# A change to a kernel

A Trainium2 kernel in Tile for eight cores. Each change is traced through the code before it is run; then its result is given, and at the end why.

## The inputs

From the reference program:

~~~python
kernel_name = 'mk_conv_preact_d2_conv_nchw512_9f81dd'
~~~

The reference program's inputs, by name, type and shape, before any split over the cores:

~~~text
x: bfloat16 [8, 512, 64, 64]
L0_conv_Wq: bfloat16 [512, 512]
L0_conv_bq: bfloat16 [512]
L0_conv_Wk: bfloat16 [512, 512]
L0_conv_bk: bfloat16 [512]
L0_conv_Wv: bfloat16 [512, 512]
L0_conv_bv: bfloat16 [512]
L1_conv_norm_g: bfloat16 [512]
L1_conv_norm_b: bfloat16 [512]
L1_conv_in_proj_w: bfloat16 [512, 128]
L1_conv_conv_w: bfloat16 [256, 4]
L1_conv_conv_b: bfloat16 [256]
L1_conv_x_proj_w: bfloat16 [40, 256]
L1_conv_dt_proj_w: bfloat16 [256, 8]
L1_conv_dt_proj_b: bfloat16 [256]
L1_conv_A_log: bfloat16 [256, 16]
L1_conv_D_param: bfloat16 [256]
L1_conv_out_proj_w: bfloat16 [128, 256]
L1_conv_proj_w: bfloat16 [512, 512]
L1_conv_proj_b: bfloat16 [512]
L1_conv_skip_scale: bfloat16 [1]
~~~

## The kernel

This version passes the check below. Parts that the changes do not touch are left out, as marked.

~~~python
from contextlib import ExitStack
import concourse.bass as bass
import concourse.tile as tile
from concourse import mybir
from concourse.libnrt import PhysicalAddress, get_dma_mask_from_physical
from concourse.replica_groups import logical_to_physical_core_id
F = mybir.ActivationFunctionType
ALU = mybir.AluOpType
AX = mybir.AxisListType
f32 = mybir.dt.float32
bf = mybir.dt.bfloat16
ET = mybir.EngineType
N_CORES = 8
C = 512
NC4 = 4
L = 4096
TM = 1024
NBLK = L // TM
STEPS = []
for _b in range(NBLK):
    for _c in range(NC4):
        if (_b, _c) in ((0, 0), (NBLK - 1, NC4 - 1)):
            STEPS += [(_b, _c, 0, 512), (_b, _c, 512, 512)]
        else:
            STEPS.append((_b, _c, 0, TM))
NK = len(STEPS)
FIN = [(b, 0, TM) for b in range(NBLK - 1)] + [(NBLK - 1, 0, 512), (NBLK - 1, 512, 512)]
NFIN = len(FIN)
DH = 2
S = 16
CS = [2, 4, 6, 12]
NCS = len(CS)
GROUPS = [list(range(N_CORES))]
def input_shard_spec():
    return {"x": (("core_a", "core_b", "hbm"), None, None, None)}
def kernel(tc: tile.TileContext, ins: dict, outs: list) -> None:
    nc = tc.nc
    out = outs[0]
    with ExitStack() as ctx:
        ctx.enter_context(nc.allow_low_precision(reason="bf16 operands, fp32 accumulation"))
        ctx.enter_context(nc.allow_non_contiguous_dma(reason="small parameter columns"))
        _body(nc, tc, ins, out, ctx)
def _body(nc, tc, ins, out, ctx):
    const = ctx.enter_context(tc.tile_pool(name="const", bufs=1))
    dram = ctx.enter_context(tc.tile_pool(name="dram", bufs=1, space=bass.MemoryType.DRAM))
    psm = ctx.enter_context(tc.tile_pool(name="psm", bufs=2, space=bass.MemoryType.PSUM))
    every = [
        dram.tile([N_CORES, 128, NC4 * FIN[b][2]], bf, name=f"every{b}", tag=f"every{b}") for b in range(NFIN)
    ]
    cc = ctx.enter_context(
        tc.collective(replica_groups=GROUPS, shared_outs=[e[:] for e in every], sems=NFIN + 1, alternate_barrier_sems=True)
    )
    ctx.enter_context(tc.manual_schedule())
    def P1(shape, dt, name):
        return const.tile(shape, dt, name=name, tag=name)
    def misc():
        return psm.tile([128, 512], f32, name="m", tag="m")
    pro = ctx.enter_context(ExitStack())
    prs = pro.enter_context(tc.tile_pool(name="pro", bufs=1))
    prp = pro.enter_context(tc.tile_pool(name="prp", bufs=1, space=bass.MemoryType.PSUM))
    def Q(shape, dt, name):
        return prs.tile(shape, dt, name=name, tag=name)
    x_sb = Q([128, NC4, L], bf, "x_sb")
    x0 = P1([128, NC4, 512], bf, "x0")
    xin = ins["x"].rearrange("o (c p) h w -> p (o c) (h w)", p=128)
    for c in range(NC4):
        nc.sync.dma_start(out=x_sb[:, c], in_=xin[:, c])
    pid = nc.sync.partition_id()
    wq = Q([128, 4, 512], bf, "wq")
    wk = Q([128, 4, 512], bf, "wk")
    wv = Q([128, 4, 512], bf, "wv")
    ipw = Q([128, 4, 128], bf, "ipw")
    for t_, k_ in ((wq, "L0_conv_Wq"), (wk, "L0_conv_Wk")):
        nc.sync.dma_start(out=t_[:], in_=ins[k_].rearrange("(n p) k -> p n k", p=128))
    bq_b = P1([128, 4], bf, "bq_b")
    nc.sync.dma_start(out=bq_b[:], in_=ins["L0_conv_bq"].rearrange("(n p) -> p n", p=128))
    nc.sync.dma_start(out=wv[:], in_=ins["L0_conv_Wv"].rearrange("(n p) k -> p n k", p=128))
    nc.sync.dma_start(out=ipw[:], in_=ins["L1_conv_in_proj_w"].rearrange("(n p) k -> p n k", p=128))
    xpw = Q([40, 256], bf, "xpw")
    nc.sync.dma_start(out=xpw[:], in_=ins["L1_conv_x_proj_w"][:, :])
    dpw = Q([128, 2, 8], bf, "dpw")
    nc.sync.dma_start(out=dpw[:], in_=ins["L1_conv_dt_proj_w"].rearrange("(n p) k -> p n k", p=128))
    opw = Q([128, 256], bf, "opw")
    nc.sync.dma_start(out=opw[:], in_=ins["L1_conv_out_proj_w"][:, :])
    ident = P1([128, 128], bf, "ident")
    nc.gpsimd.memset(ident[:], 0.0)
    nc.gpsimd.affine_select(
        out=ident[:], in_=ident[:], compare_op=ALU.not_equal, fill=1.0,
        base=0, pattern=[[-1, 128]], channel_multiplier=1,
    )
    grp = P1([128, 128], f32, "grp")
    nc.gpsimd.memset(grp[:], 1.0 / (16.0 * L))
    g3 = grp[:].rearrange("p (a b) -> p a b", b=16)
    nc.gpsimd.affine_select(
        out=g3, in_=g3, compare_op=ALU.is_ge, fill=0.0,
        base=0, pattern=[[-16, 8], [0, 16]], channel_multiplier=1,
    )
    nc.gpsimd.affine_select(
        out=g3, in_=g3, compare_op=ALU.is_ge, fill=0.0,
        base=15, pattern=[[16, 8], [0, 16]], channel_multiplier=-1,
    )
    ones_c = P1([128, 128], bf, "ones_c")
    nc.vector.memset(ones_c[:], 1.0 / C)
    dummy = P1([128, 1], f32, "dummy")
    nc.vector.memset(dummy[:], 1.0)
    ztile = Q([128, 1024], bf, "ztile")
    nc.gpsimd.memset(ztile[:], 0.0)
    def col(name, n, src):
        raw = P1([128, n], bf, name + "_r")
        nc.sync.dma_start(out=raw[:], in_=src.rearrange("(n p) -> p n", p=128))
        o = P1([128, n], f32, name)
        return o, raw
    cols = {}
    for nm, n, k_ in (
        ("bv16", 4, "L0_conv_bv"), ("norm_g", 4, "L1_conv_norm_g"), ("norm_b", 4, "L1_conv_norm_b"),
        ("conv_b", 2, "L1_conv_conv_b"), ("dt_b", 2, "L1_conv_dt_proj_b"), ("dparam", 2, "L1_conv_D_param"),
        ("proj_b", 4, "L1_conv_proj_b"),
    ):
        cols[nm] = col(nm, n, ins[k_])
    conv_wr = P1([128, 2, 4], bf, "conv_wr")
    nc.sync.dma_start(out=conv_wr[:], in_=ins["L1_conv_conv_w"].rearrange("(n p) k -> p n k", p=128))
    alog = P1([128, 2, S], bf, "alog")
    nc.sync.dma_start(out=alog[:], in_=ins["L1_conv_A_log"].rearrange("(n p) k -> p n k", p=128))
    skip_r = P1([128, 1], bf, "skip_r")
    nc.sync.dma_start(out=skip_r[:], in_=ins["L1_conv_skip_scale"].rearrange("(a b) -> a b", b=1).broadcast_to([128, 1]))
    nc.sync.dma_start(out=x0[:], in_=xin[:, :, 0:512])
    dgb = []
    for i in range(2):
        d = dram.tile([4, 128, 128 * S], bf, name=f"dgb{i}", tag=f"dgb{i}")
        for tt in range(4):
            nc.sync.dma_start(
                out=d[tt].rearrange("p (a f) -> p a f", a=2), in_=ztile[:].unsqueeze(1).broadcast_to([128, 2, 1024])
            )
        dgb.append(d)
    norm_g, norm_b, conv_b, dt_b, dparam, proj_b, bv16 = (
        cols[k_][0] for k_ in ("norm_g", "norm_b", "conv_b", "dt_b", "dparam", "proj_b", "bv16")
    )
    conv_w = P1([128, 2, 4], f32, "conv_w")
    skip_f = P1([128, 1], f32, "skip_f")
    A_neg = P1([128, 2, S], f32, "A_neg")
    skI = P1([128, 128], bf, "skI")
    dI = P1([128, 2, 128], bf, "dI")
    w_xi = P1([128, 4, 2, 128], bf, "w_xi")
    w_z = P1([128, 2, 128], bf, "w_z")
    w_xpA = P1([128, 2, 24], bf, "w_xpA")
    w_xpB = P1([128, 2, S + NCS], bf, "w_xpB")
    w_dt = P1([8, 256], bf, "w_dt")
    w_o = P1([128, 2, 128], bf, "w_o")
    w_p = P1([128, 4, 512], bf, "w_p")
    bias_o = P1([128, 4], f32, "bias_o")
    o_bf = P1([128, 4, 256], bf, "o_bf")
    r2 = P1([128, 4], f32, "r2")
    q2 = P1([128, 4], f32, "q2")
    nc.gpsimd.tensor_scalar(bv16[:], cols["bv16"][1][:], 16.0, None, ALU.mult)
    for nm in ("norm_g", "norm_b", "conv_b", "dt_b", "dparam", "proj_b"):
# ... lines 156 to 167 left out
    def wtp(dst, src, rows, eng):
        ps = prp.tile([128, 1024], bf, name="wt", tag="wt", bufs=2)
        w = src[0].shape[0]
        for i, s_ in enumerate(src):
            nc.tensor.transpose(ps[:rows, i * w : (i + 1) * w], s_, ident[:w, :w])
        p = ps[:rows, : len(src) * w]
        if eng == "a":
            nc.scalar.copy(dst, p)
        else:
            nc.vector.tensor_copy(dst, p)
# ... lines 178 to 180 left out
    xavp = [prp.tile([128, 2, 256], f32, name=f"xav{i}", tag=f"xav{i}", bufs=1) for i in range(2)]
    xsp = prp.tile([128, 2, 256], f32, name="xsp", tag="xsp", bufs=1)
    def xav_mm(c):
        v = x_sb[:, c].rearrange("p (a i w j) -> p a i w j", a=16, i=4, w=16)
        o = xavp[c // 2][:, c % 2].rearrange("p (a w) -> p a w", w=16)
        for i in range(4):
            for j in range(4):
                nc.tensor.matmul(o, ident[:], v[:, :, i, :, j], start=(i == 0 and j == 0), stop=(i == 3 and j == 3))
    def xs_mm(c):
        v = x_sb[:, c].rearrange("p (n k) -> p n k", k=16)
        for k in range(16):
            nc.tensor.matmul(xsp[:, c - 2], ident[:], v[:, :, k], start=(k == 0), stop=(k == 15))
    st3 = Q([128, 2], f32, "st3")
    HL = L // 2
# ... lines 195 to 212 left out
    def group_norm_coeffs(stats, r, q, nm):
        ps = misc()
        nc.tensor.matmul(ps[:, 0:8], grp[:], stats[:].rearrange("p c k -> p (c k)"), start=True, stop=True)
        mv = Q([128, 4, 2], f32, "mv" + nm)
        nc.vector.tensor_copy(mv[:].rearrange("p c k -> p (c k)"), ps[:, 0:8])
        va = Q([128, 4], f32, "va" + nm)
        nc.vector.tensor_tensor(va[:], mv[:, :, 0], mv[:, :, 0], ALU.mult)
        nc.vector.tensor_tensor(va[:], mv[:, :, 1], va[:], ALU.subtract)
        nc.vector.tensor_scalar(va[:], va[:], 0.0, 1e-5, ALU.max, ALU.add)
        nc.scalar.activation(r[:], va[:], F.Abs_reciprocal_sqrt)
        nc.vector.scalar_tensor_tensor(q[:], mv[:, :, 0], -1.0, r[:], ALU.mult, ALU.mult)
# ... lines 224 to 230 left out
    G = Q([128, 4, 512], bf, "G")
    for ci in range(4):
        ps = misc()
# ... lines 234 to 237 left out
    ps = misc()
# ... lines 239 to 246 left out
    RT = Q([128, 4, 256], bf, "RT")
    for ci in range(4):
        ps = misc()
# ... lines 250 to 257 left out
    V = Q([128, 2, 512], bf, "V")
    AT = Q([128, 2, 256], bf, "AT")
# ... lines 260 to 264 left out
        ps = misc()
# ... lines 266 to 280 left out
    for m in range(2):
        ps = prp.tile([128, 512], f32, name="wt", tag="wt", bufs=2)
# ... lines 283 to 297 left out
        ps = misc()
# ... lines 299 to 309 left out
    for h in range(2):
        ps = prp.tile([128, 1024], bf, name="wt", tag="wt", bufs=2)
# ... lines 312 to 321 left out
class _Act:
    FREE = (F.Identity, F.Copy, F.Square)
    def __init__(self, nc):
        self.nc, self.t, self.table = nc, 0.0, None
    def cost(self, out, func):
        n = 1
        for s_ in out.shape[1:]:
            n *= s_
        c = 0.19 + n * 0.00084
        if func not in self.FREE and func != self.table:
            c += 1.28
        return c
    def activation(self, out, in_, func, **kw):
        self.t += self.cost(out, func)
        if func not in self.FREE:
            self.table = func
        return self.nc.scalar.activation(out, in_, func, **kw)
    def copy(self, out, in_):
        self.t += self.cost(out, F.Copy)
        return self.nc.scalar.copy(out, in_)
def _main(nc, tc, ctx, out, g):
    sc = _Act(nc)
    x0, xin, ident, ones_c, dummy = g["x0"], g["xin"], g["ident"], g["ones_c"], g["dummy"]
    norm_g, norm_b, conv_b, dt_b = g["norm_g"], g["norm_b"], g["conv_b"], g["dt_b"]
    A_neg, skI, dI = g["A_neg"], g["skI"], g["dI"]
    w_xi, w_z, w_xpA, w_xpB, w_dt, w_o, w_p = (g[k] for k in ("w_xi", "w_z", "w_xpA", "w_xpB", "w_dt", "w_o", "w_p"))
    bias_o, o_bf, r2, q2, psm, const = (g[k] for k in ("bias_o", "o_bf", "r2", "q2", "psm", "const"))
    every, cc, pid, dgb = g["every"], g["cc"], g["pid"], g["dgb"]
    UN = DH * S
    NU = NK * UN
    DA_BUFS = 7
    Y_LAG = 4
    CB_AHEAD = 3
    work = ctx.enter_context(tc.tile_pool(name="work", bufs=2))
    psu = ctx.enter_context(tc.tile_pool(name="psu", bufs=2, space=bass.MemoryType.PSUM))
    psy = ctx.enter_context(tc.tile_pool(name="psy", bufs=1, space=bass.MemoryType.PSUM))
    drs = ctx.enter_context(tc.tile_pool(name="drs", bufs=2, space=bass.MemoryType.DRAM))
    def misc():
        return psm.tile([128, 512], f32, name="m", tag="m")
    def miscb():
        return psm.tile([128, 1024], bf, name="mb", tag="m")
    def W(shape, dt, tag, bufs=2):
        return work.tile(shape, dt, name=tag, tag=tag, bufs=bufs)
    negI = const.tile([128, 128], bf, name="negI", tag="negI")
    nc.gpsimd.tensor_scalar(negI[:], ident[:], -1.0, None, ALU.mult)
    hstate = const.tile([128, NC4 * UN], bf, name="hstate", tag="hstate")
    dga, dgc = [], []
    rs, bo, proj_b, ins = g["rs"], g["bo"], g["proj_b"], g["ins"]
    pbox = W([128, NC4 * TM], bf, "ym", 1)
    pw = pbox[:, 0:2048].rearrange("p (n k) -> p n k", k=512)
    g_row, b_row, jb = (pbox[:, 2048 + i * 512 : 2560 + i * 512] for i in range(3))
    xbox1 = W([128, NC4, TM], bf, "xr", 1)
    pg = xbox1[:, :, 512:1024]
    nc.sync.dma_start(out=pw, in_=ins["L1_conv_proj_w"].rearrange("(n p) k -> p n k", p=128))
    nc.sync.dma_start(out=g_row, in_=ins["L1_conv_norm_g"].rearrange("(a b) -> a b", a=1).broadcast_to([128, 512]))
    nc.sync.dma_start(out=b_row, in_=ins["L1_conv_norm_b"].rearrange("(a b) -> a b", a=1).broadcast_to([128, 512]))
    def fold_proj():
        for oi in range(4):
            nc.vector.scalar_tensor_tensor(pg[:, oi], pw[:, oi], 1.0, g_row, ALU.mult, ALU.mult, accum_out=rs[:, oi : oi + 1])
        for oi in range(4):
            nc.vector.scalar_tensor_tensor(jb, pw[:, oi], 1.0, b_row, ALU.mult, ALU.mult, accum_out=bo[:, oi : oi + 1])
        nc.vector.tensor_tensor(bias_o[:], bo[:], proj_b[:], ALU.add)
        nc.vector.tensor_scalar(rs[:], rs[:], 1.0 / C, None, ALU.mult)
        for oi in range(4):
            nc.vector.tensor_scalar(pg[:, oi], pg[:, oi], rs[:, oi : oi + 1], None, ALU.subtract)
    wps = {}
    def wp_p(j):
        ps = wps[j] = miscb()
        for i in range(4):
            nc.tensor.transpose(ps[:, i * 128 : (i + 1) * 128], pg[:, i, j * 128 : (j + 1) * 128], ident[:])
    def wp_a(j):
        sc.copy(w_p[:, j], wps.pop(j)[:, :512])
    zbox = W([128, 8, 64, NCS], bf, "dgC")
    ztile = zbox[:].rearrange("p t i s -> p (t i s)")[:, :TM]
    nc.gpsimd.memset(ztile, 0.0)
    for i in range(2):
        dga.append(g["dram"].tile([8, 128, 64 * S], bf, name=f"dga{i}", tag=f"dga{i}"))
        dgc.append(g["dram"].tile([8, 128, 64 * NCS], bf, name=f"dgc{i}", tag=f"dgc{i}"))
    def dga_zero(i, q):
        nc.sync.dma_start(
            out=dga[i][2 * q : 2 * q + 2].rearrange("t p f -> p t f"), in_=ztile.unsqueeze(1).broadcast_to([128, 2, TM])
        )
    def dgc_zero(i, q):
        nc.sync.dma_start(
            out=dgc[i][4 * q : 4 * q + 4].rearrange("t p f -> p t f"),
            in_=ztile[:, : 64 * NCS].unsqueeze(1).broadcast_to([128, 4, 64 * NCS]),
        )
    HS = [slice(j * 512, (j + 1) * 512) for j in range(2)]
    hooks = {}
    def at(n, f, *a):
        hooks.setdefault(n, []).append((f, a))
    def run_now(seq):
        for _, f, a in sorted(seq, key=lambda e: e[0]):
            f(*a)
    xn_t, st, ymt = {}, {}, {}
    soft = set()
    def stats_tasks(src, off, TL, need_mu, base, t_sq, add, first=False, b=None):
        nj = TL // 512
        b = {} if b is None else b
        HS = [slice(off + j * 512, off + (j + 1) * 512) for j in range(nj)]
        def sq(j):
            s = W([128, NC4, 512], bf, "t4", 1)
            if first:
                for c in range(NC4):
                    nc.vector.tensor_tensor(s[:, c], src()[:, c, HS[j]], src()[:, c, HS[j]], ALU.mult)
            else:
                sc.activation(s[:], src()[:, :, HS[j]], F.Square)
            b["sq"] = s
        def pm(j):
            p = misc()
            for c in range(NC4):
                nc.tensor.matmul(p[:], ones_c[:], src()[:, c, HS[j]], start=(c == 0), stop=(c == 3))
            b["pm"] = p
        def m2(j):
            if "va" not in b:
                b["va"] = W([128, TM], f32, "va", 1)
                b["rstd"] = W([128, TM], bf, "rstd", 1)
                if need_mu:
                    b["mu"] = W([128, TM], bf, "mu", 1)
            sc.activation(b["va"][:, HS[j]], b["pm"][:], F.Square)
            if need_mu:
                sc.copy(b["mu"][:, HS[j]], b["pm"][:])
        def pq(j):
            p = misc()
            for c in range(NC4):
                nc.tensor.matmul(p[:], ones_c[:], b["sq"][:, c], start=(c == 0), stop=(c == 3))
            b["pq"] = p
        def va(j):
            v = b["va"][:, HS[j]]
            nc.vector.scalar_tensor_tensor(v, b["pq"][:], 1e-5, v, ALU.add, ALU.subtract)
        def rsq():
            sc.activation(b["rstd"][:, off : off + TL], b["va"][:, off : off + TL], F.Abs_reciprocal_sqrt)
            if first == 2:
                sc.activation(dummy[:], dummy[:], F.Silu)
        for j in range(nj):
            t = base[j] if isinstance(base, tuple) else base + 2 * j
            add(t, sq, j)
            add(t, pm, j)
            add(t + 1, m2, j)
            add(t + 1, pq, j)
            add(t + (2 if first else 3), va, j)
        add(max(t_sq, t + (3 if first else 4)), rsq)
        return b
    def ln_in_tasks(blk, off, TL, box, t_h, t_st, t_sq, t_nm, add, first=0, add_rest=None, rest=None, spread=False):
        t0 = TM * blk + off
        nj = TL // 512
        xs = slice(off, off + TL)
        HS = [slice(off + j * 512, off + (j + 1) * 512) for j in range(nj)]
        def xload():
            if blk == 0:
                box["x", off] = xbox1
                nc.sync.dma_start(out=xbox1[:, :, 0:TL], in_=xin[:, :, t0 : t0 + TL])
                return
            box["x", off] = W([128, NC4, TL], bf, "xr", 1)
            nc.sync.dma_start(out=box["x", off][:], in_=xin[:, :, t0 : t0 + TL])
        if t0 == 0:
            box["x", off] = x0
        else:
            add(t_h - 4, xload)
        def hp(c, j):
            if "hb" not in box:
                box["hb"] = W([128, NC4, TM], bf, "hb", 1)
            ps = misc()
            a = t0 + j * 512
            nc.tensor.matmul(ps[:], ident[:], box["x", off][:, c, j * 512 : j * 512 + 512], start=True, stop=False)
            ob = o_bf[:, c, a // 16 : a // 16 + 32].unsqueeze(2).broadcast_to([128, 32, 16])
            nc.tensor.matmul(ps[:].rearrange("p (a b) -> p a b", b=16), ident[:], ob, start=False, stop=True)
            box[c, j] = ps
        def ha(c, j):
            sc.activation(box["hb"][:, c, HS[j]], box.pop((c, j))[:], F.Identity, bias=q2[:, c : c + 1], scale=r2[:, c : c + 1])
        for c in range(NC4):
            for j in range(nj):
                t = t_h + ((8, 14, 9, 15, 12, 16, 13, 17)[c * nj + j] if spread else c)
                add(t, hp, c, j)
            for j in range(nj):
                t = t_h + ((8, 14, 9, 15, 12, 16, 13, 17)[c * nj + j] if spread else c)
                add(t + 1, ha, c, j)
        b = stats_tasks(lambda: box["hb"], off, TL, True, t_st, t_sq, add, first, b=box)
        def norm(c):
            if off == 0:
# ... lines 502 to 506 left out
            d = box["hb"][:, c, xs]
            if spread and c == 0:
                nc.vector.tensor_tensor(b["mu"][:, xs], b["mu"][:, xs], b["rstd"][:, xs], ALU.mult)
            if not spread:
                nc.vector.tensor_tensor(d, d, b["mu"][:, xs], ALU.subtract)
            nc.vector.tensor_tensor(d, d, b["rstd"][:, xs], ALU.mult)
        def xnp(c, j):
            ps = box["n", c, j] = misc()
            nc.tensor.matmul(ps[:], ident[:], box["hb"][:, c, HS[j]], start=True, stop=False)
            nc.tensor.matmul(ps[:], negI[:], b["mu"][:, HS[j]], start=False, stop=True)
        def xnq(c, j):
            o = 3 + off + j * 512
            sc.activation(
                xn_t[blk, c][:, o : o + 512], box.pop(("n", c, j))[:], F.Identity,
                bias=norm_b[:, c : c + 1], scale=norm_g[:, c : c + 1],
            )
        def xna(c):
            sc.activation(
                xn_t[blk, c][:, 3 + off : 3 + off + TL], box["hb"][:, c, xs], F.Identity,
                bias=norm_b[:, c : c + 1], scale=norm_g[:, c : c + 1],
            )
        for c in range(NC4):
            ad, t = (add, t_nm) if c == 0 or add_rest is None else (add_rest, 0)
            dl = rest[c] if rest and c else (0, 10, 25, 33)[c] if spread else c
            ad(t + dl, norm, c)
            if spread:
                for j in range(nj):
                    ad(t + dl + 1 + j, xnp, c, j)
                    ad(t + dl + 2 + j, xnq, c, j)
            else:
                ad(t + dl + 1, xna, c)
    def stage_a_tasks(k, w, add):
        blk, c, off, TL = STEPS[k]
        cur = STEPS[k - 1][3] if k else 512
        nj = TL // 512
        wide = TL == 512
        NT = 4 if wide else 8
        dg = (dgb if wide else dga)[k % 2]
        d = {}
        st[k] = d
        ps_ = {}
        def alloc():
            d["xc"] = W([128, DH, TL], bf, "xc")
            d["zs"] = W([128, DH, TL], bf, "zs")
            d["dt"] = W([128, DH, TL], bf, "dt")
            d["dtxT"] = W([128, NT, 256], bf, "dtxT")
            d["diag"] = W([128, NT, 128 if wide else 64, S], bf, "diag")
            if not wide:
                d["dgC"] = W([128, NT, 64, NCS], bf, "dgC")
            d["cd"] = drs.tile([S, TL], bf, name="cd", tag="cd", bufs=2)
            d["xn"] = xn_t[blk, c]
        def s1p(h, j, z):
            ps = misc()
            xn = d["xn"]
            if z:
                nc.tensor.matmul(ps[:], w_z[:, h], xn[:, off + 3 + j * 512 : off + 515 + j * 512], start=True, stop=True)
            else:
                for tap in range(4):
                    nc.tensor.matmul(ps[:], w_xi[:, tap, h], xn[:, off + tap + j * 512 : off + tap + j * 512 + 512], start=(tap == 0), stop=(tap == 3))
            ps_[h, j, z] = ps
        def s1a(h, j, z):
            ps = ps_.pop((h, j, z))
            if z:
                sc.activation(d["zs"][:, h, HS[j]], ps[:], F.Silu)
            else:
                sc.activation(d["xc"][:, h, HS[j]], ps[:], F.Silu, bias=conv_b[:, h : h + 1])
        order = [(h, j, zz) for j in range(nj) for h in range(DH) for zz in range(2)]
        if k == 0:
            order = [(h, 0, zz) for zz in range(2) for h in range(DH)]
        no = len(order)
        add(w, alloc)
        add(w, s1p, *order[0])
        add(w, s1p, *order[1])
        nw = no // 2
        if k == 0:
            add(w + 1, s1a, *order[0])
            add(w + 1, s1a, *order[1])
            add(w + 1.6, s1p, *order[2])
            add(w + 1.7, s1p, *order[3])
            add(w + 1.8, s1a, *order[2])
            add(w + 2, s1a, *order[3])
        else:
            for i, o in enumerate(order):
                add(w + 1 + i // 2, s1a, *o)
                if i + 2 < no:
                    add(w + 1 + i // 2, s1p, *order[i + 2])
        def rp(j):
            if j == 0:
                d["rows"] = W([24, TL], bf, "rows", 1)
            ps = misc()
            for h in range(DH):
                nc.tensor.matmul(ps[:24], w_xpA[:, h], d["xc"][:, h, HS[j]], start=(h == 0), stop=(h == 1))
            ps_["r", j] = ps
        def ra(j):
            sc.copy(d["rows"][:, HS[j]], ps_.pop(("r", j))[:24])
        def cdd():
            nc.sync.dma_start(out=d["cd"][:], in_=d["rows"][8:24])
        def bp():
            ps = misc()
            SW = S if wide else S + NCS
            for tt in range(NT):
                for q in range(1 if wide else 2):
                    if wide:
                        sl, o = slice(tt * 128, tt * 128 + 128), ps[:, tt * SW : (tt + 1) * SW]
                    else:
                        sl, o = slice(q * 512 + tt * 64, q * 512 + tt * 64 + 64), ps[q * 64 : q * 64 + 64, tt * SW : (tt + 1) * SW]
                    for h in range(DH):
                        nc.tensor.matmul(o, d["xc"][:, h, sl], w_xpB[:, h, 0:SW], start=(h == 0), stop=(h == 1))
            ps_["b"] = ps
        def ba():
            SW = S if wide else S + NCS
            d["bT"] = W([128, NT, SW], bf, "bT", 1)
            sc.copy(d["bT"][:].rearrange("p t s -> p (t s)"), ps_.pop("b")[:, : NT * SW])
        def dgw():
            P = 128 if wide else 64
            for q in range(128 // P):
                v = dg[:, q * P : (q + 1) * P, 0:S]
                ap = [list(a) for a in v.ap]
                dst = bass.AP(v.tensor, v.offset, [[P * S + S, P], ap[0], [1, S]])
                nc.sync.dma_start(out=dst, in_=d["bT"][q * P : (q + 1) * P, :, 0:S])
                if not wide:
                    v = dgc[k % 2][:, q * P : (q + 1) * P, 0:NCS]
                    ap = [list(a) for a in v.ap]
                    dst = bass.AP(v.tensor, v.offset, [[P * NCS + NCS, P], ap[0], [1, NCS]])
                    nc.sync.dma_start(out=dst, in_=d["bT"][q * P : (q + 1) * P, :, S:])
        def dgcr():
            nc.sync.dma_start(
                out=d["dgC"][:].rearrange("p t i s -> p t (i s)"), in_=dgc[k % 2][:].rearrange("t p f -> p t f")
            )
        def dgr(tt):
            nc.sync.dma_start(out=d["diag"][:, tt], in_=dg[tt].rearrange("p (i s) -> p i s", s=S))
        def dgx(tt, eng):
            eng.tensor_tensor(
                d["diag"][:, tt], ident[:].unsqueeze(2).broadcast_to([128, 128, S]),
                d["bT"][:, tt].unsqueeze(1).broadcast_to([128, 128, S]), ALU.mult,
            )
        w2 = w + nw + 1
        if k == 0:
            w2 = w + 1.5
            add(w2, rp, 0)
            add(w2 + 0.15, ra, 0)
            add(w2 + 0.4, bp)
            add(w2 + 0.6, ba)
            add(w2 + 0.6, cdd)
            add(w2 + 0.6, dgw)
            add(w2 + 2.1, dgx, 2, nc.gpsimd)
            add(w2 + 2.1, dgx, 0, nc.vector)
            add(w2 + 2.2, dgr, 3)
        else:
            for j in range(nj):
                add(w2, rp, j)
                add(w2 + 1, ra, j)
            add(w2 + 1, bp)
            add(w2 + 2, ba)
            add(w2 + 2, cdd)
            add(w2 + 3, dgw)
            for tt in range(NT):
                add(w2 + 5 + tt, dgr, tt)
            if not wide:
                add(w2 + 9, dgcr)
        def dp(h, j):
            ps = misc()
            nc.tensor.matmul(ps[:], w_dt[:, h * 128 : (h + 1) * 128], d["rows"][0:8, HS[j]], start=True, stop=True)
            ps_["d", h, j] = ps
        def da(h, j):
            sc.activation(d["dt"][:, h, HS[j]], ps_.pop(("d", h, j))[:], F.Softplus, bias=dt_b[:, h : h + 1])
        w3 = w2 + (3 if cur == 512 else 5)
        if k == 0:
            add(w3 + 2, lambda: sc.activation(dummy[:], dummy[:], F.Exp))
            add(w3 + 5.1, dgx, 1, nc.vector)
        od = [(h, j) for h in range(DH) for j in range(nj)]
        add(w3, dp, *od[0])
        add(w3, dp, *od[1])
        for o in od[:2]:
            add(w3 + 1, da, *o)
        for o in od[2:]:
            add(w3 + 2, dp, *o)
        for o in od[2:]:
            add(w3 + 2, da, *o)
        pe_ = nc.gpsimd if cur == 1024 else nc.vector
        def dx():
            d["dtx"] = W([128, DH, TL], bf, "t4", 1)
            for h in range(DH):
                pe_.tensor_tensor(d["dtx"][:, h], d["dt"][:, h], d["xc"][:, h], ALU.mult)
        def a0c():
            d["dt0"] = W([128, DH], f32, "dt0", 2)
            nc.gpsimd.tensor_copy(d["dt0"][:], d["dt"][:, :, 0])
        def a0e():
            d["a0"] = W([128, DH, S], f32, "a0", 2)
            for h in range(DH):
                sc.activation(d["a0"][:, h], A_neg[:, h], F.Exp, scale=d["dt0"][:, h : h + 1])
        def a0m(h):
            d["c0", h] = W([128, S], bf, f"c0{h}", 2)
            nc.gpsimd.tensor_tensor(
                d["c0", h][:], d["a0"][:, h], hstate[:, c * UN + h * S : c * UN + (h + 1) * S], ALU.mult
            )
        if blk > 0 or off > 0:
            add(w3 + 3, a0c)
            add(w3 + 5, a0e)
            add(w3 + 6, a0m, 0)
            add(k * UN + 4 if off > 0 else w3 + 6, a0m, 1)
        def tpp(tg):
            ps = miscb()
            for i in range(4):
                tt = tg * 4 + i
                for h in range(DH):
                    o = slice(i * 256 + h * 128, i * 256 + h * 128 + 128)
                    if wide:
# ... lines 715 to 720 left out
        def tpa(tg):
            sc.copy(d["dtxT"][:, tg * 4 : tg * 4 + 4].rearrange("p t d -> p (t d)"), ps_.pop(("t", tg))[:])
# ... lines 723 to 729 left out
    def info(n):
        k, i = divmod(n, UN)
        h, s = divmod(i, S)
        return k, i, h, s, STEPS[k][3]
    def cont(k):
        return STEPS[k][0] > 0 or STEPS[k][2] > 0
    def exp_u(n):
        k, i, h, s, TL = info(n)
        t = W([128, TM], f32, "dA", DA_BUFS)
        sc.activation(t[:, :TL], st[k]["dt"][:, h], F.Exp, scale=A_neg[:, h, s : s + 1])
        dA[n] = t
    def cb_u(n):
        k, i, h, s, TL = info(n)
        t = W([128, TM], bf, "cb", 5)
        nc.sync.dma_start(out=t[:, :TL], in_=st[k]["cd"][s : s + 1, :].broadcast_to([128, TL]))
        cb[n] = t
    def mm_u(n):
        k, i, h, s, TL = info(n)
        d = st[k]
        t = psu.tile([128, TM], f32, name="u", tag="u")
        hs = slice(h * 128, (h + 1) * 128)
        if TL == 512:
            for tt in range(4):
                f0 = tt == 0 and cont(k)
                nc.tensor.matmul(t[:, tt * 128 : tt * 128 + 128], d["dtxT"][:, tt, hs], d["diag"][:, tt, :, s], start=True, stop=not f0)
                if f0:
                    nc.tensor.matmul(t[:, 0:1], ident[:], d["c0", h][:, s : s + 1], start=False, stop=True)
        else:
            for tt in range(8):
                for q in range(2):
                    r = slice(q * 64, q * 64 + 64)
                    o = q * 512 + tt * 64
                    f0 = o == 0 and cont(k)
                    nc.tensor.matmul(t[:, o : o + 64], d["dtxT"][r, tt, hs], d["diag"][r, tt, :, s], start=True, stop=not f0)
                    if f0:
                        nc.tensor.matmul(t[:, 0:1], ident[:], d["c0", h][:, s : s + 1], start=False, stop=True)
        u[n] = t
    def scan_u(n):
        k, i, h, s, TL = info(n)
        t = W([128, TM], bf, "hh", 5)
        nc.vector.tensor_tensor_scan(t[:, :TL], dA.pop(n)[:, :TL], u.pop(n)[:, :TL], 0.0, ALU.mult, ALU.add)
        hh[n] = t
    def is_c(n):
        k, i, h, s, TL = info(n)
        skip = {0: (12, 18, 20, 22, 28), 1: (12, 22, 28), 2: (4, 12, 20, 22, 28), 3: (12, 22, 28)}[STEPS[k][1]]
        return TL == 1024 and s in CS and i not in skip
    def tp_c(n):
        ps = miscb()
        for tt in range(8):
            for q in range(2):
                sl = hh[n][:, q * 512 + tt * 64 : q * 512 + tt * 64 + 64]
                nc.tensor.transpose(ps[q * 64 : q * 64 + 64, tt * 128 : tt * 128 + 128], sl, ident[:])
        cps[n] = ps
    def cp_c(n):
        t = W([128, 8, 128], bf, "hT", 2)
        sc.copy(t[:].rearrange("p t d -> p (t d)"), cps.pop(n)[:])
        z[n] = t
    def z_u(n):
        k, i, h, s, TL = info(n)
        blk, c, off, _ = STEPS[k]
        if not is_c(n):
            t = W([128, TM], bf, "z", 6)
            e = nc.vector if n in (NU - 6, NU - 4, NU - 2, NU - 1) else nc.gpsimd
            e.tensor_tensor(t[:, :TL], hh[n][:, :TL], cb.pop(n)[:, :TL], ALU.mult)
            z[n] = t
        if blk * TM + off + TL < L:
            idx = c * UN + i
            nc.sync.dma_start(out=hstate[:, idx : idx + 1], in_=hh[n][:, TL - 1 : TL])
    def y_u(n):
        k, i, h, s, TL = info(n)
        if s == 0:
            ybox[0] = psy.tile([128, TM], f32, name="y", tag="y")
        y = ybox[0]
        zz = z.pop(n)
# ... lines 804 to 814 left out
    def ycopy(k, h):
        TL = STEPS[k][3]
        if h == 0:
            st[k]["yg"] = W([128, DH, TL], bf, "yg", 1)
        sc.copy(st[k]["yg"][:, h], ybox[0][:, :TL])
    def gate(k, h):
        v = st[k]["yg"][:, h]
        e = nc.gpsimd if STEPS[k][3] == TM and (h == 0 or STEPS[k + 1][3] == TM) else nc.vector
        e.tensor_tensor(v, v, st[k]["zs"][:, h], ALU.mult)
    def op_p(k, j):
        blk, c, off, _ = STEPS[k]
        d = st[k]
        ps = misc()
        for h in range(DH):
            nc.tensor.matmul(ps[:], w_o[:, h], d["yg"][:, h, HS[j]], start=(h == 0), stop=False)
        nc.tensor.matmul(ps[:], skI[:], d["xn"][:, off + 3 + j * 512 : off + 515 + j * 512], start=False, stop=True)
        d["op", j] = ps
    def op_a(k, j):
        blk, c, off, _ = STEPS[k]
        if blk not in ymt:
            ymt[blk] = W([128, NC4, TM], bf, "ym", 1)
        sc.copy(ymt[blk][:, c, off + j * 512 : off + j * 512 + 512], st[k].pop(("op", j))[:])
    def final_x(box, blk):
        box["x"] = W([128, NC4, TM], bf, "xr", 1)
        nc.sync.dma_start(out=box["x"][:], in_=xin[:, :, blk * TM : (blk + 1) * TM])
    def final_tasks(fi, xbox, t_st, t_sq, t_nm, t_pr, t_send, t_out, add, pieces, sp=1):
        blk, off, TL = FIN[fi]
        t0 = blk * TM + off
        nj = TL // 512
        box = {}
        xs = slice(off, off + TL)
        HX = [slice(off + j * 512, off + (j + 1) * 512) for j in range(nj)]
        last = fi == NFIN - 1
        b = {} if last else stats_tasks(lambda: ymt[blk], off, TL, False, t_st, t_sq, add, False)
        def norm(c):
            v = ymt[blk][:, c, xs]
            nc.vector.tensor_tensor(v, v, b["rstd"][:, xs], ALU.mult)
# ... lines 852 to 869 left out
        def pa(o, j):
            sc.activation(box["osb"][:, o, HS[j]], box.pop((o, j))[:], F.Identity, bias=bias_o[:, o : o + 1])
        if last:
# ... lines 873 to 880 left out
            def xop(o):
                ps = box[o] = misc()
                a = t0
                nc.tensor.matmul(ps[:], ident[:], xbox["x"][:, o, xs], start=True, stop=False)
                ob = o_bf[:, o, a // 16 : a // 16 + 32].unsqueeze(2).broadcast_to([128, 32, 16])
                nc.tensor.matmul(ps[:].rearrange("p (a b) -> p a b", b=16), ident[:], ob, start=False, stop=True)
            def xoa(o):
                sc.activation(xo[:, o], box.pop(o)[:], F.Identity, bias=bias_o[:, o : o + 1])
            def sq3():
                sc.activation(sq[:, 0:3], ym[:, 0:3, xs], F.Square)
            def st3():
                for nm, v in (("m", lambda c: ym[:, c, xs]), ("q", lambda c: sq[:, c])):
                    p = stp[nm] = misc()
                    for c in range(3):
                        nc.tensor.matmul(p[:], ones_c[:], v(c), start=(c == 0), stop=False)
            def pj3(o):
                if o % 2 == 0:
                    pj["t"] = psu.tile([128, TM], f32, name="u", tag="u")
                pj[o] = pj["t"][:, (o % 2) * 512 : (o % 2) * 512 + 512]
                for c in range(3):
                    nc.tensor.matmul(pj[o], w_p[:, c, o * 128 : (o + 1) * 128], ym[:, c, xs], start=(c == 0), stop=False)
            def pj4(o):
                nc.tensor.matmul(pj[o], w_p[:, 3, o * 128 : (o + 1) * 128], ym[:, 3, xs], start=False, stop=True)
            def rest():
# ... lines 905 to 907 left out
                op = psy.tile([128, TM], f32, name="y", tag="y")[:, :TL]
# ... lines 909 to 946 left out
        od = out.rearrange("r (c p) h w -> r c p (h w)", p=128)
        def send(pi, c0, c1, parts=1, last=True):
            osb = box["osb"]
            recv = cc.sems[fi + pi]
# ... lines 951 to 966 left out
        def put(rc):
            with tc.If(pid == 0):
                for r, c0, c1 in rc:
                    nc.sync.dma_start(
                        out=od[r, c0:c1, :, t0 : t0 + TL].rearrange("c p t -> p c t"),
                        in_=every[fi][r][:, c0 * TL : c1 * TL].rearrange("p (c t) -> p c t", t=TL),
                    )
        if pieces == 1:
            if TL == TM:
                for i, t in enumerate(t_send):
                    add(t, send, 0, i, i + 1, NC4, i == NC4 - 1)
            else:
# ... lines 979 to 982 left out
            else:
                for i in range(0, 32, 2):
                    j = i // 2
                    add(t_out + (2 * j if j < 6 else UN - 21 + 2 * j), put, allp[i : i + 2])
        else:
            h = NC4 // pieces
            for p in range(pieces):
                box["send", p] = lambda p=p: send(p, p * h, (p + 1) * h)
                box["put", p] = lambda p=p: put([(r, p * h, (p + 1) * h) for r in range(N_CORES)])
        return box
    dA, cb, u, hh, z, cps, ybox = {}, {}, {}, {}, {}, {}, [None]
    pre = []
    def eadd(n, f, *a):
        pre.append((n, f, a))
    box0 = {}
    ln_in_tasks(0, 0, 512, box0, 0, 5, 9, 11, eadd, 2, at, (0, 18, 34, 64))
    stage_a_tasks(0, 20, eadd)
    eadd(20.9, fold_proj)
    def pe_warm():
        ps = misc()
        for _ in range(8):
            nc.tensor.matmul(ps[:], ident[:], x0[:, 0], start=True, stop=True)
    eadd(8, pe_warm)
    for j in range(4):
        at(2 * UN + 1 + 2 * j, wp_p, j)
        at(2 * UN + 2 + 2 * j, wp_a, j)
    ln_in_tasks(0, 512, 512, box0, 0, 5, 8, 9, lambda n, f, *a: (at if n >= 0 else eadd)(n, f, *a), 1, at, (0, 20, 37, 67))
    run_now(pre)
    for i in range(2):
        for q in range(4):
            at(i * 24 + 8 + q * 3, dga_zero, i, q)
        for q in range(2):
            at(i * 24 + 20 + q * 3, dgc_zero, i, q)
    noexp = set()
    SIL = 12
    for k in range(NK):
        blk, c, off, TL = STEPS[k]
        o = k * UN
        if k > 0:
            nj = STEPS[k - 1][3] // 512
            q = 2 if nj == 1 else 0
            at(o + 6 - q // 2, gate, k - 1, 1)
            for j in range(nj):
                at(o + 8 - q, op_p, k - 1, j)
                at(o + 9 - q, op_a, k - 1, j)
        at(o + (21 if TL == TM else 24), gate, k, 0)
        if c == 0 and blk > 0:
            final_tasks(blk - 1, {}, o + 10, o + 17, o + 18, o + 17, (o + 28, o + 33, o + 37, o + 41), o + UN + 10, at, 1, (2, 8, 10, 13, 15, 17, 19, 21))
        if k == NK - 1:
            xlast = {}
            final_tasks(NFIN - 2, xlast, o + 8, o + 12, o + 13, o + 13, o + 22, o + 29, at, 1, 2)
            flast = []
            at(o + 21, lambda: flast.append(final_tasks(NFIN - 1, xlast, o + 22, 0, 0, 0, 0, 0, at, 2)))
        if c == 1 and blk + 1 < NBLK:
            ln_in_tasks(blk + 1, 0, TM, {}, o + 18, (o + UN + 1, o + UN + 5), o + UN + 23, o + UN + 25, at, spread=True)
        if k + 1 < NK:
            noexp.update(stage_a_tasks(k + 1, o + SIL, at))
    for n in range(CB_AHEAD):
        cb_u(n)
# ... lines 1042 to 1046 left out
    sc.t = 0.0
    for n in range(NU + Y_LAG + 2):
        TL = info(min(n, NU - 1))[4]
        dur = 2.25 if TL == 1024 else 1.18
        slot_end = max(slot_end, fin.get(n, 0.0)) + dur
        sc.t = max(sc.t, slot_end - dur)
# ... lines 1053 to 1092 left out
~~~

## The check

Each version is built for the chip and then run in the instruction-level simulator with its race detector on. The run must end, and the outputs must be finite and agree with the reference within bounds. A version can fail by a data race, a semaphore race, a deadlock, NaN or inf, wrong values, a read of memory that it has not written, or a refusal by the build. The simulator fills memory that was never written with NaN and refuses most reads of bytes that still belong to an earlier tile. Tile gives a tile its slot at its first write; tiles of one tag take their slots in the order in which the code first writes them, while other ready work may be reordered; a deadlock over slots is found when the kernel is built.

## Change 1, to the kernel above

~~~diff
--- before.py
+++ after.py
@@ -19,7 +19,7 @@
 STEPS = []
 for _b in range(NBLK):
     for _c in range(NC4):
-        if (_b, _c) in ((0, 0), (NBLK - 1, NC4 - 1)):
+        if (_b, _c) == (NBLK - 1, NC4 - 1):
             STEPS += [(_b, _c, 0, 512), (_b, _c, 512, 512)]
         else:
             STEPS.append((_b, _c, 0, TM))
@@ -61,7 +61,8 @@
     def Q(shape, dt, name):
         return prs.tile(shape, dt, name=name, tag=name)
     x_sb = Q([128, NC4, L], bf, "x_sb")
-    x0 = P1([128, NC4, 512], bf, "x0")
+    pg = P1([128, 4, 512], bf, "pg")
+    half = P1([128, 64], bf, "half")
     xin = ins["x"].rearrange("o (c p) h w -> p (o c) (h w)", p=128)
     for c in range(NC4):
         nc.sync.dma_start(out=x_sb[:, c], in_=xin[:, c])
@@ -72,7 +73,7 @@
     ipw = Q([128, 4, 128], bf, "ipw")
     for t_, k_ in ((wq, "L0_conv_Wq"), (wk, "L0_conv_Wk")):
         nc.sync.dma_start(out=t_[:], in_=ins[k_].rearrange("(n p) k -> p n k", p=128))
-    bq_b = P1([128, 4], bf, "bq_b")
+    bq_b = Q([128, 4], bf, "bq_b")
     nc.sync.dma_start(out=bq_b[:], in_=ins["L0_conv_bq"].rearrange("(n p) -> p n", p=128))
     nc.sync.dma_start(out=wv[:], in_=ins["L0_conv_Wv"].rearrange("(n p) k -> p n k", p=128))
     nc.sync.dma_start(out=ipw[:], in_=ins["L1_conv_in_proj_w"].rearrange("(n p) k -> p n k", p=128))
@@ -88,6 +89,7 @@
         out=ident[:], in_=ident[:], compare_op=ALU.not_equal, fill=1.0,
         base=0, pattern=[[-1, 128]], channel_multiplier=1,
     )
+    nc.gpsimd.tensor_tensor(half[:], ident[:, 0:64], ident[:, 64:128], ALU.add)
     grp = P1([128, 128], f32, "grp")
     nc.gpsimd.memset(grp[:], 1.0 / (16.0 * L))
     g3 = grp[:].rearrange("p (a b) -> p a b", b=16)
@@ -106,7 +108,7 @@
     ztile = Q([128, 1024], bf, "ztile")
     nc.gpsimd.memset(ztile[:], 0.0)
     def col(name, n, src):
-        raw = P1([128, n], bf, name + "_r")
+        raw = Q([128, n], bf, name + "_r")
         nc.sync.dma_start(out=raw[:], in_=src.rearrange("(n p) -> p n", p=128))
         o = P1([128, n], f32, name)
         return o, raw
@@ -117,13 +119,12 @@
         ("proj_b", 4, "L1_conv_proj_b"),
     ):
         cols[nm] = col(nm, n, ins[k_])
-    conv_wr = P1([128, 2, 4], bf, "conv_wr")
+    conv_wr = Q([128, 2, 4], bf, "conv_wr")
     nc.sync.dma_start(out=conv_wr[:], in_=ins["L1_conv_conv_w"].rearrange("(n p) k -> p n k", p=128))
-    alog = P1([128, 2, S], bf, "alog")
+    alog = Q([128, 2, S], bf, "alog")
     nc.sync.dma_start(out=alog[:], in_=ins["L1_conv_A_log"].rearrange("(n p) k -> p n k", p=128))
-    skip_r = P1([128, 1], bf, "skip_r")
+    skip_r = Q([128, 1], bf, "skip_r")
     nc.sync.dma_start(out=skip_r[:], in_=ins["L1_conv_skip_scale"].rearrange("(a b) -> a b", b=1).broadcast_to([128, 1]))
-    nc.sync.dma_start(out=x0[:], in_=xin[:, :, 0:512])
     dgb = []
     for i in range(2):
         d = dram.tile([4, 128, 128 * S], bf, name=f"dgb{i}", tag=f"dgb{i}")
@@ -341,7 +342,7 @@
         return self.nc.scalar.copy(out, in_)
 def _main(nc, tc, ctx, out, g):
     sc = _Act(nc)
-    x0, xin, ident, ones_c, dummy = g["x0"], g["xin"], g["ident"], g["ones_c"], g["dummy"]
+    pg, half, xin, ident, ones_c, dummy = g["pg"], g["half"], g["xin"], g["ident"], g["ones_c"], g["dummy"]
     norm_g, norm_b, conv_b, dt_b = g["norm_g"], g["norm_b"], g["conv_b"], g["dt_b"]
     A_neg, skI, dI = g["A_neg"], g["skI"], g["dI"]
     w_xi, w_z, w_xpA, w_xpB, w_dt, w_o, w_p = (g[k] for k in ("w_xi", "w_z", "w_xpA", "w_xpB", "w_dt", "w_o", "w_p"))
@@ -371,7 +372,7 @@
     pw = pbox[:, 0:2048].rearrange("p (n k) -> p n k", k=512)
     g_row, b_row, jb = (pbox[:, 2048 + i * 512 : 2560 + i * 512] for i in range(3))
     xbox1 = W([128, NC4, TM], bf, "xr", 1)
-    pg = xbox1[:, :, 512:1024]
+    nc.sync.dma_start(out=xbox1[:], in_=xin[:, :, 0:TM])
     nc.sync.dma_start(out=pw, in_=ins["L1_conv_proj_w"].rearrange("(n p) k -> p n k", p=128))
     nc.sync.dma_start(out=g_row, in_=ins["L1_conv_norm_g"].rearrange("(a b) -> a b", a=1).broadcast_to([128, 512]))
     nc.sync.dma_start(out=b_row, in_=ins["L1_conv_norm_b"].rearrange("(a b) -> a b", a=1).broadcast_to([128, 512]))
@@ -413,6 +414,8 @@
     def run_now(seq):
         for _, f, a in sorted(seq, key=lambda e: e[0]):
             f(*a)
+    noexp = set()
+    SIL = 12
     xn_t, st, ymt = {}, {}, {}
     soft = set()
     def stats_tasks(src, off, TL, need_mu, base, t_sq, add, first=False, b=None):
@@ -468,14 +471,10 @@
         xs = slice(off, off + TL)
         HS = [slice(off + j * 512, off + (j + 1) * 512) for j in range(nj)]
         def xload():
-            if blk == 0:
-                box["x", off] = xbox1
-                nc.sync.dma_start(out=xbox1[:, :, 0:TL], in_=xin[:, :, t0 : t0 + TL])
-                return
             box["x", off] = W([128, NC4, TL], bf, "xr", 1)
             nc.sync.dma_start(out=box["x", off][:], in_=xin[:, :, t0 : t0 + TL])
         if t0 == 0:
-            box["x", off] = x0
+            box["x", off] = xbox1
         else:
             add(t_h - 4, xload)
         def hp(c, j):
@@ -489,7 +488,10 @@
             box[c, j] = ps
         def ha(c, j):
             sc.activation(box["hb"][:, c, HS[j]], box.pop((c, j))[:], F.Identity, bias=q2[:, c : c + 1], scale=r2[:, c : c + 1])
-        for c in range(NC4):
+        for c, j in [(c, j) for j in range(nj) for c in range(NC4)] if blk == 0 else []:
+            add(t_h + j * NC4 + c, hp, c, j)
+            add(t_h + j * NC4 + c + 1, ha, c, j)
+        for c in range(NC4 if blk else 0):
             for j in range(nj):
                 t = t_h + ((8, 14, 9, 15, 12, 16, 13, 17)[c * nj + j] if spread else c)
                 add(t, hp, c, j)
@@ -537,7 +539,7 @@
                 ad(t + dl + 1, xna, c)
     def stage_a_tasks(k, w, add):
         blk, c, off, TL = STEPS[k]
-        cur = STEPS[k - 1][3] if k else 512
+        cur = STEPS[k - 1][3] if k else TM
         nj = TL // 512
         wide = TL == 512
         NT = 4 if wide else 8
@@ -551,7 +553,7 @@
             d["dt"] = W([128, DH, TL], bf, "dt")
             d["dtxT"] = W([128, NT, 256], bf, "dtxT")
             d["diag"] = W([128, NT, 128 if wide else 64, S], bf, "diag")
-            if not wide:
+            if not wide and k > 0:
                 d["dgC"] = W([128, NT, 64, NCS], bf, "dgC")
             d["cd"] = drs.tile([S, TL], bf, name="cd", tag="cd", bufs=2)
             d["xn"] = xn_t[blk, c]
@@ -572,19 +574,27 @@
                 sc.activation(d["xc"][:, h, HS[j]], ps[:], F.Silu, bias=conv_b[:, h : h + 1])
         order = [(h, j, zz) for j in range(nj) for h in range(DH) for zz in range(2)]
         if k == 0:
-            order = [(h, 0, zz) for zz in range(2) for h in range(DH)]
+            order = [(h, j, 0) for j in range(nj) for h in range(DH)]
+            zord = [(h, j, 1) for h in range(DH) for j in range(nj)]
+            at(SIL + 5, s1p, *zord[0])
+            at(SIL + 5, s1p, *zord[1])
+            for o in zord[:2]:
+                at(SIL + 5, s1a, *o)
+            at(SIL + 6, s1p, *zord[2])
+            at(SIL + 6, s1p, *zord[3])
+            for o in zord[2:]:
+                at(SIL + 6, s1a, *o)
+            noexp.update((SIL + 5, SIL + 6))
         no = len(order)
         add(w, alloc)
         add(w, s1p, *order[0])
         add(w, s1p, *order[1])
         nw = no // 2
         if k == 0:
-            add(w + 1, s1a, *order[0])
-            add(w + 1, s1a, *order[1])
-            add(w + 1.6, s1p, *order[2])
-            add(w + 1.7, s1p, *order[3])
-            add(w + 1.8, s1a, *order[2])
-            add(w + 2, s1a, *order[3])
+            for i, o in enumerate(order):
+                add(w + 1, s1a, *o)
+                if i + 2 < no:
+                    add(w + 1, s1p, *order[i + 2])
         else:
             for i, o in enumerate(order):
                 add(w + 1 + i // 2, s1a, *o)
@@ -637,21 +647,22 @@
             nc.sync.dma_start(out=d["diag"][:, tt], in_=dg[tt].rearrange("p (i s) -> p i s", s=S))
         def dgx(tt, eng):
             eng.tensor_tensor(
-                d["diag"][:, tt], ident[:].unsqueeze(2).broadcast_to([128, 128, S]),
-                d["bT"][:, tt].unsqueeze(1).broadcast_to([128, 128, S]), ALU.mult,
+                d["diag"][:, tt], half[:].unsqueeze(2).broadcast_to([128, 64, S]),
+                d["bT"][:, tt, 0:S].unsqueeze(1).broadcast_to([128, 64, S]), ALU.mult,
             )
         w2 = w + nw + 1
         if k == 0:
             w2 = w + 1.5
-            add(w2, rp, 0)
-            add(w2 + 0.15, ra, 0)
-            add(w2 + 0.4, bp)
-            add(w2 + 0.6, ba)
-            add(w2 + 0.6, cdd)
-            add(w2 + 0.6, dgw)
-            add(w2 + 2.1, dgx, 2, nc.gpsimd)
-            add(w2 + 2.1, dgx, 0, nc.vector)
-            add(w2 + 2.2, dgr, 3)
+            for j in range(nj):
+                add(w2, rp, j)
+                add(w2 + 0.2, ra, j)
+            add(w2 + 0.3, bp)
+            add(w2 + 0.4, ba)
+            add(w2 + 0.5, cdd)
+            for tt in (5, 6, 7):
+                add(w2 + 0.6, dgx, tt, nc.gpsimd)
+            for tt in (0, 1):
+                add(w2 + 0.6, dgx, tt, nc.vector)
         else:
             for j in range(nj):
                 add(w2, rp, j)
@@ -670,10 +681,11 @@
             ps_["d", h, j] = ps
         def da(h, j):
             sc.activation(d["dt"][:, h, HS[j]], ps_.pop(("d", h, j))[:], F.Softplus, bias=dt_b[:, h : h + 1])
-        w3 = w2 + (3 if cur == 512 else 5)
+        w3 = w2 + (0.7 if k == 0 else 3 if cur == 512 else 5)
         if k == 0:
-            add(w3 + 2, lambda: sc.activation(dummy[:], dummy[:], F.Exp))
-            add(w3 + 5.1, dgx, 1, nc.vector)
+            add(w3 + 3, lambda: sc.activation(dummy[:], dummy[:], F.Exp))
+            for tt in (2, 3, 4):
+                add(w3 + 5.1, dgx, tt, nc.vector)
         od = [(h, j) for h in range(DH) for j in range(nj)]
         add(w3, dp, *od[0])
         add(w3, dp, *od[1])
@@ -683,7 +695,7 @@
             add(w3 + 2, dp, *o)
         for o in od[2:]:
             add(w3 + 2, da, *o)
-        pe_ = nc.gpsimd if cur == 1024 else nc.vector
+        pe_ = nc.gpsimd if cur == 1024 and k > 0 else nc.vector
         def dx():
             d["dtx"] = W([128, DH, TL], bf, "t4", 1)
             for h in range(DH):
@@ -772,7 +784,7 @@
     def is_c(n):
         k, i, h, s, TL = info(n)
         skip = {0: (12, 18, 20, 22, 28), 1: (12, 22, 28), 2: (4, 12, 20, 22, 28), 3: (12, 22, 28)}[STEPS[k][1]]
-        return TL == 1024 and s in CS and i not in skip
+        return k > 0 and TL == 1024 and s in CS and i not in skip
     def tp_c(n):
         ps = miscb()
         for tt in range(8):
@@ -995,26 +1007,23 @@
     def eadd(n, f, *a):
         pre.append((n, f, a))
     box0 = {}
-    ln_in_tasks(0, 0, 512, box0, 0, 5, 9, 11, eadd, 2, at, (0, 18, 34, 64))
+    ln_in_tasks(0, 0, TM, box0, 0, (5, 9), 13, 14, eadd, 2, at, (0, 3, 22, 38))
     stage_a_tasks(0, 20, eadd)
     eadd(20.9, fold_proj)
+    for j in range(4):
+        at(UN + 1 + 2 * j, wp_p, j)
+        at(UN + 2 + 2 * j, wp_a, j)
     def pe_warm():
         ps = misc()
         for _ in range(8):
-            nc.tensor.matmul(ps[:], ident[:], x0[:, 0], start=True, stop=True)
-    eadd(8, pe_warm)
-    for j in range(4):
-        at(2 * UN + 1 + 2 * j, wp_p, j)
-        at(2 * UN + 2 + 2 * j, wp_a, j)
-    ln_in_tasks(0, 512, 512, box0, 0, 5, 8, 9, lambda n, f, *a: (at if n >= 0 else eadd)(n, f, *a), 1, at, (0, 20, 37, 67))
+            nc.tensor.matmul(ps[:], ident[:], xbox1[:, 0, 0:512], start=True, stop=True)
+    eadd(13.5, pe_warm)
     run_now(pre)
     for i in range(2):
         for q in range(4):
-            at(i * 24 + 8 + q * 3, dga_zero, i, q)
+            at(i * 24 + 1 + q * 2, dga_zero, 1 - i, q)
         for q in range(2):
-            at(i * 24 + 20 + q * 3, dgc_zero, i, q)
-    noexp = set()
-    SIL = 12
+            at(i * 24 + 9 + q * 2, dgc_zero, 1 - i, q)
     for k in range(NK):
         blk, c, off, TL = STEPS[k]
         o = k * UN
~~~

### Trace

1. The diff, in order.
- `STEPS`: block 0, channel chunk 0 becomes one 1024-wide step, so `NK` goes from 18 to 17.
- Const `x0` goes; const `pg` [128,4,512] and `half` [128,64] come. `bq_b`, the `_r` columns, `conv_wr`, `alog` and `skip_r` move to the prologue pool.
- `xbox1` (tag `xr`, one slot) is loaded whole at the start of `_main`; `pg` leaves it.
- `noexp` and `SIL` move up.
- `ln_in_tasks`: block 0 reads `xbox1`; its `hp`/`ha` run j-outer.
- `stage_a_tasks(0)`: no `dgC`, z halves go to hooks 17 and 18, `dgx` builds all eight diag tiles, new times, `dx` on vector.
- `is_c` needs k > 0.
- One `ln_in_tasks` call for block 0, `wp_p`/`wp_a` at 33 to 40, `pe_warm` at 13.5, and the zeroing of `dga`/`dgc` reordered.

2. Do the steps pick the right scratch? Steps 15 and 16 are wide and use `dgb[1]` and `dgb[0]`, both zeroed in the prologue. Step 0 calls neither `dgw` nor `dgr`. Step 1 uses index 1: `dga_zero(1, q)` runs at 1, 3, 5, 7 and `dgc_zero(1, q)` at 9, 11. With w = 12, nw = 4 and w2 = 17, its `dgw` is at 20. Step 2 uses index 0, zeroed at 25 to 35, with `dgw` at 52. The order is sound.

3. Is the diag of step 0 right? `half[p, i]` is `ident[p, i] + ident[p, 64 + i]`, which is 1 where i = p mod 64. `bp` puts token q*512 + tt*64 + p at partition q*64 + p, and `mm_u` reads rows `q*64` on. `dgx` covers 5, 6, 7, then 0, 1, then 2, 3, 4: all eight. The operands are [128,64,16] in SBUF, and `bT[:, tt, 0:S]` drops the four extra columns. GpSimd writes `half` after `ident`, and Tile tracks that dependence. Values hold.

4. Buffers. `xbox1` is last read in the prelude (`hp`, `pe_warm`), and the next `xr` write is `xload` at 32+18-4 = 46. `pbox` is last read by `fold_proj` in the prelude; `ym` is next written at 41. `hb` is read until `xna(3)` at 39, and block 1 writes it from 59. `va` and `mu` are next written at about 66, `rstd` at 87. For `dgC`, zbox has one slot, step 1 the other, and step 2 reads into zbox's slot at 58, after the last zeroing at 35. Const loses 4096 bytes and gains 4096 + 128, less several small tiles, so space does not grow to matter. The lookups `g["pg"]` and `g["half"]` depend on how `g` is made, which is left out.

5. The prelude and tag `m`, two PSUM slots shared by `misc()` and `miscb()`. At 4: `ha(3,0)`, then `hp(0,1)`. At 5: `ha(0,1)`, `hp(1,1)`, `sq`, `pm`. At 6: `ha(1,1)`, `hp(2,1)`, `m2`, `pq`. At 7: `ha(2,1)`, `hp(3,1)`, `va`. At most two tiles live, and each Scalar reader needs no later release. `sq(1)` at 9 follows `pq(0)` at 6 and `ha(3,1)` at 8. At 21: `s1a`, `s1p`, `s1a`, `s1p`, `s1a`, `s1a`; then `rp`, `rp`, `ra`, `ra`, `bp`, `ba`. No cycle in what is printed.

6. The moved z halves. `zord` is (0,0), (0,1), (1,0), (1,1), each with z = 1. `gate(0, 0)` at 21 reads `zs[:, 0]`, written by the pair at 17; `gate(0, 1)` at 32+6 = 38 reads the pair from 18. Data arrives in time. Does tag `m` have room? These hooks are entered while `stage_a_tasks(0, 20, eadd)` runs, before the loop enters step 1's tasks, and `at` appends.

7. Hook 17. Step 1 has w = 12, with `s1a` at 13 to 16, so its s1 tiles are all consumed by 16. List at 17: `s1p` z0, `s1p` z1, `s1a` z0, `s1a` z1, then `add(w2, rp, j)` for j = 0, 1. The two z tiles are released by their Silu; `rp(0)` and `rp(1)` then take both slots. Their readers are `add(w2 + 1, ra, j)`, at 18.

8. Hook 18. The first entries are `at(SIL + 6, s1p, *zord[2])`, `s1p` z3, then `s1a` for both; only afterwards come step 1's `ra(0)`, `ra(1)` and `bp`.
- TensorE: z2's matmul needs a slot of `m`, and both belong to `rp(0)` and `rp(1)`.
- Those are read only by `ra`, through `sc.copy(d["rows"][:, HS[j]], ...)` on ScalarE.
- ScalarE: `s1a` z2 precedes `ra(0)` in program order. The Trainium skill's PSUM page states that ScalarE's queue is strict FIFO.

So Silu z2 waits for matmul z2, which waits for the release of an `rp` tile, which waits for `ra(0)` queued behind Silu z2.

9. Could anything break the cycle? `psm` has `bufs=2`, and neither `misc()` nor `miscb()` overrides it. `sc.activation` and `sc.copy` both issue on `nc.scalar`, so no other engine can drain `rp`. `tc.manual_schedule()` is entered and names an order set by the code; were ready work moved, `ra(0)` ahead of Silu z2 would open it. The loop that runs the hooks is left out, so list order within a hook is not shown. The printed tasks are entered as `s1a` then `s1p` of the next pair, which suits list order. By contrast, final tasks at o+10 can make `s1p` wait for a slot too, but there the freeing `m2` or `va` is never behind the waiting `s1a`.

10. The rest. `cb_u` for units 0 to 2 suits `is_c` being false in step 0. `wp_p` at 33, 35, 37, 39 reads `pg` after the `fold_proj` of the prelude. The moved raw tiles have no visible reader in `_main`; their readers lie in left-out prologue lines.

11. Weighing: values, zeroing order and buffer lifetimes close on the printed lines. The one fault is the slot cycle at hook 18 over tag `m`, between TensorE and ScalarE, met when the kernel is built. It is certain if hooks run in list order, and the doubt lies in the left-out loop. The forecast is a deadlock.

Verdict before the run: it deadlocks (chance of passing: 24 in 100).

### Result

The version deadlocked.

~~~text
concourse.bass_interp.DeadlockException: Deadlock detected!
Tile m_1486 (needed by I-1487, InstMatmult from kernel.py::564) is waiting for a slot of tag 'm' (without tag= or offset=, a tile's tag is its name) of pool 'psm' (bufs=2); all of that tag's slots are held by m_1454, m_1457.
If the tiles on a line above must be live at the same time, raise bufs= for their tag or give some of them another tag.
Core 0, ins I-1489, InstMatmult from kernel.py::564 deadlocked waiting for instruction I-1487, InstMatmult from kernel.py::564 to start in instruction I-1489
Core 0, ins I-1490, InstActivation from kernel.py::339 deadlocked waiting for instruction I-1487, InstMatmult from kernel.py::564 to complete in instruction I-1490
Core 0, ins I-1491, InstActivation from kernel.py::339 deadlocked waiting for instruction I-1489, InstMatmult from kernel.py::564 to complete in instruction I-1491
Core 0, ins I-1491, InstActivation from kernel.py::339 deadlocked waiting for instruction I-1490, InstActivation from kernel.py::339 to start in instruction I-1491
Core 0, ins I-1492, InstTensorCopy from kernel.py::342 deadlocked waiting for instruction I-1491, InstActivation from kernel.py::339 to start in instruction I-1492
Core 0, ins I-1493, InstTensorCopy from kernel.py::342 deadlocked waiting for instruction I-1492, InstTensorCopy from kernel.py::342 to start in instruction I-1493
Core 0, ins I-1495, InstMatmult from kernel.py::624 deadlocked waiting for instruction I-1489, InstMatmult from kernel.py::564 to start in instruction I-1495
Core 0, ins I-1496, InstMatmult from kernel.py::624 deadlocked waiting for instruction I-1495, InstMatmult from kernel.py::624 to start in instruction I-1496
Core 0, ins I-1496, InstMatmult from kernel.py::624 deadlocked waiting for instruction I-1489, 
~~~

## Trying a fix

Step 8 found this fault. The waiting `m_1486` (I-1487, line 564) is the z2 tile; `m_1454` and `m_1457` are the `rp` tiles, and their copies I-1492 and I-1493 (line 342) stand behind the Silus I-1490 and I-1491. The second z pair must take and leave its slots before `rp`.

~~~diff
--- before.py
+++ after.py
@@ -581,8 +581,8 @@
             for o in zord[:2]:
                 at(SIL + 5, s1a, *o)
-            at(SIL + 6, s1p, *zord[2])
-            at(SIL + 6, s1p, *zord[3])
+            at(SIL + 5, s1p, *zord[2])
+            at(SIL + 5, s1p, *zord[3])
             for o in zord[2:]:
-                at(SIL + 6, s1a, *o)
+                at(SIL + 5, s1a, *o)
             noexp.update((SIL + 5, SIL + 6))
         no = len(order)
~~~

Hook 17 then runs two z matmul groups, their two Silus, the next two groups and their Silus, and only then `rp(0)` and `rp(1)`. Each wait for a slot of `m` points to an earlier ScalarE entry, and hook 18 begins with the `ra` copies. `noexp` still holds 17 and 18. The risks are the left-out placing of Exp work by `sc.t`, and a later slot or race fault that the first deadlock hid; neither shows on the printed lines. Chance of passing: 80 in 100.

The patched version passed the check.

The run confirms that with all four z halves in hook 17 the deadlock is gone and the check passes; the patched version was not run on a chip. The patch cures the fault for the check. It gives up only the spread of the z work over hooks 17 and 18, and keeps 18 in `noexp` although no Silu of step 0 is left there.

## Why change 1 failed

The rule is the one the message shows: a tile waits while all slots of its tag are held, and under `tc.manual_schedule()` engines start their instructions in the order set by the code, so the readers that free those slots may not all be queued behind the reader of the waiting tile.

The first kernel had step 0's z halves in the prelude, after its single `rp` (w + 1.5). That tile held one slot, and its `ra` (w + 1.65) stood ahead of the second z matmul (w + 1.7) and of both z Silus.

On a chip. The build stops while the instructions are being ordered, so no program exists and nothing reaches a chip.

The trace in hindsight. Steps 7 and 8 hold and decided the case. Step 10 errs in a detail: not every reader of the moved raw tiles is left out, since `nc.gpsimd.tensor_scalar(bv16[:], cols["bv16"][1][:], 16.0, None, ALU.mult)` is printed in the prologue. Step 9 left open whether hooks keep list order and whether ready work could move `ra(0)` forward; the message settles both for this case. Step 9's remark that the freeing `m2` or `va` is "never behind the waiting `s1a`" holds for entry order (`m2` is entered first at o+13, `va` is on the Vector engine), but the full order of the Vector queue rests on left-out lines. Steps 4 and 10 also leaned on unprinted lines for `g` and the raw tiles; the patched version, which keeps those lines, raised no objection. No second fault was named.

To carry over. When tasks that take slots of a shared tag are moved to a later hook, list the tag's live tiles at that hook in entry order, and check that the readers freeing the tag's slots are not all queued on their engine behind the reader of the tile still waiting for one.
